# A change to a kernel

A Trainium2 kernel in raw Bass. Each change is traced through the code before it is run; then its result is given, and at the end why.

## The kernel

This version passes the check below. Parts that the changes do not touch are left out, as marked.

~~~python
from contextlib import ExitStack
import concourse.bass as bass
from concourse import mybir
ALU = mybir.AluOpType
ACT = mybir.ActivationFunctionType
AX_X = mybir.AxisListType.X
F32 = mybir.dt.float32
BF16 = mybir.dt.bfloat16
I32 = mybir.dt.int32
DVE_ENGINE = mybir.EngineType.DVE
PE_ENGINE = mybir.EngineType.PE
ACT_ENGINE = mybir.EngineType.Activation
SP_ENGINE = mybir.EngineType.SP
P = 128
TILES = 4
GE = TILES * P
SG = 4
SE = SG * GE
W = 64
EPS = 1e-5
NEWTON = 3
NEWTON_START = 0x5f375a86
RSTD_STEPS = 3 + 3 * NEWTON
BT = 4
XCH = 2
RING = 4
PAIR = 2
PE2 = PAIR * GE
EF_LAG, MSG_LAG, H_LAG, SUM_LAG, ADD_LAG, SUPER_LAG = 1, 2, 3, 3, 4, 6
RAW, RAW_BEFORE = 8, 4
ORDER = [0, 2, 1, 3]
SRC_AT = 7
W1, IDS = W + 1, 13
# ... lines 34 to 40 stand in the diff
    SUPERS = 1 + E // SE
    G = SUPERS * SG
    SHARED = SUPERS * SE - E
    PAIRS = G // PAIR
    BODY = 4
    SLOTS = PAIR * BODY
    TURNS = SUPERS // 2
    SPAN_TABLES = 4
# ... lines 49 to 54 stand in the diff
    LAST = N - FULL * BN
    BLOCKS = [(P, BT)] * FULL + [(LAST, 1)]
    CHUNKS = FULL // XCH
    JOBS = BLOCKS + [(P, BT)] * RAW_BEFORE
    ZERO = -(-(N + W) // len(BLOCKS))
    assert C == P and F == 64 and E % SE and SUPERS % 2 == 0 and P < G <= 2 * P
    assert FULL % XCH == 0 and 0 < LAST <= P and 0 < SHARED <= GE
    assert TILES * C == BT * C and BT * C == BN and RAW == 2 * SG == SLOTS and RAW_BEFORE == SG
    table = nc.dram_tensor("node_table", (N, C), F32).ap()
    spans_dram = nc.dram_tensor("spans_dram", (G, 2), I32).ap()
    with ExitStack() as ctx:
        def sb(name, shape, dt=F32):
            return ctx.enter_context(nc.sbuf_tensor(name, shape, dt))
        def psum(name, shape):
            return ctx.enter_context(nc.psum_tensor(name, shape, F32))
        def sem(name):
            return ctx.enter_context(nc.semaphore(name))
        ident = sb("ident", [P, P])
        window_ids = sb("window_ids", [P, W])
        split_ids = sb("split_ids", [P, W1 // IDS, IDS + 1])
        we1 = sb("we1", [P, C])
        we2 = sb("we2", [P, C])
        wn1 = sb("wn1", [P, 2, C])
        wn2 = sb("wn2", [P, C])
        be1_c, be2_c, wt_c, bt_c = (sb(n, [P, 1]) for n in ("be1_c", "be2_c", "wt_c", "bt_c"))
        bn1_all = sb("bn1_all", [P, C])
        bn2_all = sb("bn2_all", [P, C])
        x_sb = sb("x_sb", [P, len(BLOCKS), BT * C])
        staged_own = sb("staged_own", [P, 3, BT * C])
        raw_own = sb("raw_own", [P, RAW - RAW_BEFORE, GE])
        acc = sb("acc", [P, 2, N + W])
        sums, counts = acc[:, 0, :], acc[:, 1, :]
        zero_c = sb("zero_c", [P, 1])
        src_rows = sb("src_rows", [P, 2, GE], I32)
        dst_rows = sb("dst_rows", [P, 2, GE], I32)
        span_f = sb("span_f", [P, 2, 2])
        span_i = sb("span_i", [P, 2, 2], I32)
        src_e = sb("src_e", [P, G, TILES], I32)
        raw_e = sb("raw_e", [P, RAW, TILES], I32)
        dst_e = sb("dst_e", [P, G, TILES])
        own_edges = sb("own_edges", [P, TILES])
        dst_more = sb("dst_more", [P, TILES])
        spans = sb("spans", [1, G, 2], I32)
        widths = sb("widths", [1, G])
        widest = sb("widest", [1, SUPERS], I32)
        widest_all = sb("widest_all", [1, 1], I32)
        least_from = sb("least_from", [1, 2, 2 * SUPERS])
        lowest = sb("lowest", [1, SUPERS], I32)
        ea = [sb(f"ea{i}", [P, SG, TILES * F]) for i in range(2)]
        ew = [sb(f"ew{i}", [P, SG, GE]) for i in range(2)]
        eaT = sb("eaT", [P, 2, PAIR * 2 * P])
        h1 = sb("h1", [P, 2, PE2])
        tw = sb("tw", [P, 2, PE2])
# ... lines 108 to 113 stand in the diff
        found = sb("found", [P, BODY, PAIR, 2, W])
        hits_more = sb("hits_more", [P, W])
        ids_f = h[:, 0:4, :].rearrange("p (a b) e -> p a b e", a=2)
        table_sb = ([h1[:, b // 2, b % 2 * GE:(b % 2 + 1) * GE] for b in range(RING)] + [tw[:, 0, 0:GE]]
                    + [gathered[:, b, :] for b in range(SLOTS)])
        raw_rows = ([h[:, SLOTS - RAW_BEFORE + g, :] for g in range(RAW_BEFORE)]
                    + [raw_own[:, g, :] for g in range(RAW - RAW_BEFORE)])
        raw_pairs = [h[:, 4:6, :], h[:, 6:8, :], raw_own[:, 0:2, :], raw_own[:, 2:4, :]]
        xT = efw[:, :, :].rearrange("p a (b t n) -> p (a b) t n", b=2, t=BT)
        staged_sums, staged_counts = staged_own[:, 0, :], staged_own[:, 1, :]
        y_rows = staged_own[:, 2, :].rearrange("p (t c) -> p t c", c=C)
        psH = psum("psH", [P, 2, GE])
        psT = psum("psT", [P, PAIR * 2 * P])
        psS = psum("psS", [P, 512])
        psE = psum("psE", [P, 2, GE])
        psM = psum("psM", [P, PAIR, GE])
        sums_at = [psS[:, 0:PAIR * W], psS[:, 512 - PAIR * W:512]]
        pair_sums = psS[:, :].rearrange("p (a w) -> p a w", w=W)[:, 0:512 // W:512 // W - 1, :]
        y_ps = psS[:, PAIR * W:PAIR * W + 2 * C]
        last_banks = [psS[:, 0:PAIR * W], psM[:, 0, 0:PAIR * W]]
        last_sums = [last_banks[q][:, q * W:(q + 1) * W] for q in range(PAIR)]
        xT_banks = [psT[:, :], psS[:, :]]
        table_banks = [psE[:, 0, :], psE[:, 1, :], psM[:, 0, :], psM[:, 1, :]]
        end_banks = [psT[:, 0:C], psE[:, 1, 0:C], psH[:, 0, 0:C], psH[:, 1, 0:C]]
        ids_banks = [[psH[:, 0, :], psH[:, 1, :]], [psM[:, 0, :], psM[:, 1, :]]]
        raw_bank = psS[:, :]
        raw_xT = onehot[:, 1, :, :].rearrange("p t w -> p (t w)")[:, 0:GE]
        wn1_in, weights_in, late_in, src_in, dst_in = (
            sem(n) for n in ("wn1_in", "weights_in", "late_in", "src_in", "dst_in"))
        x_in = [sem(f"x_in{i}") for i in range(CHUNKS + 1)]
        table_out = [sem(f"table_out{i}") for i in range(3)]
        span_out, spans_in = sem("span_out"), sem("spans_in")
        ea_in = [sem(f"ea_in{i}") for i in range(BODY)]
        ew_in = [sem(f"ew_in{i}") for i in range(BODY)]
        raw_e_in = [sem(f"raw_e_in{i}") for i in range(3)]
        raw_in = [sem(f"raw_in{i}") for i in range(RAW)]
# ... lines 150 to 156 stand in the diff
        xT_ps, xT_ready, table_ps, table_ready = (sem(n) for n in ("xT_ps", "xT_ready", "table_ps", "table_ready"))
        raw_xT_ps, raw_xT_ready, raw_ps, raw_ready = (
            sem(n) for n in ("raw_xT_ps", "raw_xT_ready", "raw_ps", "raw_ready"))
        own_ready, own_step = sem("own_ready"), sem("own_step")
        src_cast, dst_cast = sem("src_cast"), sem("dst_cast")
        dst_shifted, dst_kept = sem("dst_shifted"), sem("dst_kept")
        src_ps, dst_ps, src_e_ready, dst_e_ready = (
            sem(n) for n in ("src_ps", "dst_ps", "src_e_ready", "dst_e_ready"))
        span_found, span_ready, spans_ready = (sem(n) for n in ("span_found", "span_ready", "spans_ready"))
        eaT_ps, eaT_ready, h1_ps, h1_ready, tw_ready = (
            sem(n) for n in ("eaT_ps", "eaT_ready", "h1_ps", "h1_ready", "tw_ready"))
        ef_ps, efw_ready, msg_ps, pre_ready, h_ready = (
            sem(n) for n in ("ef_ps", "efw_ready", "msg_ps", "pre_ready", "h_ready"))
        onehot_ready, hits_ready, last_counted = (sem(n) for n in ("onehot_ready", "hits_ready", "last_counted"))
        sum_ps, sums_ready, acc_added, y_copied = (
            sem(n) for n in ("sum_ps", "sums_ready", "acc_added", "y_copied"))
        last_pre, last_h = sem("last_pre"), sem("last_h")
        more_first, more_onehot, more_moved, more_hits, more_counted, more_sum, more_added = (
            sem(n) for n in ("more_first", "more_onehot", "more_moved", "more_hits", "more_counted", "more_sum",
                             "more_added"))
        staged, lowest_step, mean_var_ready = sem("staged"), sem("lowest_step"), sem("mean_var_ready")
        end_ps, end_y = sem("end_ps"), sem("end_y")
        mean_var = sb("mean_var", [P, BT + 1, 2])
        var, half, rstd, shift = (sb(n, [P, BT + 1]) for n in ("var", "half", "rstd", "shift"))
        bits = sb("bits", [P, BT + 1], I32)
        class Room:
            def __init__(self, name, rows, n, at, free, bank, sums, counts, y, x_at):
                self.rows, self.bank, self.sums, self.counts, self.y, self.x_at = rows, bank, sums, counts, y, x_at
                self.at = at
                self.stats = sb(f"{name}_stats", [rows, n, 6])
                self.y_ps, self.y_ready, self.stats_ready, self.moments_ready = (
                    sem(f"{name}_{what}") for what in ("y_ps", "y_ready", "stats_ready", "moments_ready"))
                self.rstd_step, self.shift_ready, self.y_done = (
                    sem(f"{name}_{what}") for what in ("rstd_step", "shift_ready", "y_done"))
# ... lines 191 to 193 left out
        full = Room("full", P, BT, at=slice(0, BT), free=1, bank=psM[:, 0, :], sums=staged_sums, counts=staged_counts, y=y_rows,
                    x_at=lambda b, t, n: x_sb[:, bass.ds(b, 1), t * C:(t + n) * C]
                    .rearrange("p a (t c) -> p (a t) c", c=C))
        last = Room("last", LAST, 1, at=slice(BT, BT + 1), free=0, bank=psE[:, 0, :], sums=sums[:, FULL * BN:N], counts=counts[:, FULL * BN:N],
                    y=tiled(x_sb[0:LAST, FULL, 0:C]), x_at=lambda b, t, n: tiled(x_sb[0:LAST, FULL, t * C:(t + n) * C]))
        block = ctx.enter_context(nc.Block())
        def by_block(a):
            return a[0:FULL * BN].rearrange("(b p t) c -> p b (t c)", p=P, t=BT), a[FULL * BN:N]
        x_blocks, x_last = by_block(x)
        out_blocks, out_last = by_block(out)
        table_blocks, table_last = by_block(table)
# ... lines 205 to 207 left out
        def wait_table(eng):
            for r, n in enumerate((RING, RING, len(BLOCKS) - 2 * RING)):
# ... lines 210 to 228 left out
        def main_loop(eng, engine, step, finish, end, held):
# ... lines 230 to 235 left out
            most = nc.values_load(widest_all[0:1, 0:1], engines=(engine,), min_val=0, max_val=N - 1)
            with eng.If(most < W):
# ... lines 238 to 265 left out
        def lowest_of(engine, i):
            return nc.values_load(lowest[0:1, bass.ds(i * 2 - 2, 1)], engines=(engine,), min_val=0, max_val=N - 1)
        def finish_one(eng, blocks, low, work, last):
            b = eng.snap(blocks, min_val=0, max_val=FULL)
            with eng.If(low - b * BN >= BN):
                work(eng.snap(blocks, min_val=0, max_val=FULL - 1))
                if last:
                    eng.reg_add(blocks, blocks, 1)
        def widest_of(engine, m):
            return nc.values_load(widest[0:1, bass.ds(m, 1)], engines=(engine,), min_val=0, max_val=N - 1)
        def span_of(engine, g):
            return (nc.values_load(spans[0:1, bass.ds(g, 1), 0], engines=(engine,), min_val=0, max_val=N - 1),
                    nc.values_load(spans[0:1, bass.ds(g, 1), 1], engines=(engine,), min_val=0, max_val=N - 1))
        def least_of(engine, g):
            return nc.values_load_multi_w_load_instructions(
                spans[0:1, bass.ds(g, PAIR), 0], engines=(engine,), min_val=0, max_val=N - 1,
                skip_runtime_bounds_check_because="the least of the group's nodes, which the inputs bound")[1]
        def by_group(a):
            return [a[E - SE:E].rearrange("(g e) -> g e", e=GE),
                    a[0:(P - SG) * GE].rearrange("(g e) -> g e", e=GE),
                    a[(P - SG) * GE:(G - SG) * GE].rearrange("(g e) -> g e", e=GE)]
        col, row = "(c a) -> c a", "(a c) -> a c"
        loads_first = [(wn1[:, :, :], Wn1.rearrange("(a k) c -> k a c", k=P)),
                       (bn1_all[:, :], bn1.rearrange(row, a=1).to_broadcast([P, C]))]
# ... lines 290 to 293 left out
        loads_late = [(wn2[:, :], Wn2), (bn2_all[:, :], bn2.rearrange(row, a=1).to_broadcast([P, C]))]
        N_WEIGHTS = len(loads_act) + len(loads_sp)
        @block.sync
        def _(sp):
            def load_x(c):
                sp.dma_start(x_sb[:, c * XCH:(c + 1) * XCH, :],
                             x_blocks[:, c * XCH:(c + 1) * XCH, :]).then_inc(x_in[c], 16)
            def load_rows(tile, a, landed):
                last, first, second = by_group(a)
                for to, of in ((tile[0:SG, 0, :], last), (tile[SG:P, 0, :], first), (tile[0:ROWS[1], 1, :], second)):
                    sp.dma_start(to, of).then_inc(landed, 16)
            def edges_of(n):
                return (E - SE if n < 2 else (n // 2 - 1) * SE) + n % 2 * PE2
            def load_edges(n):
                sp.dma_start(ea[n // 2 % 2][:, n % 2 * PAIR:(n % 2 + 1) * PAIR, :],
                             edge_attr[bass.ds(edges_of(n), PE2), :].rearrange("(g p j) f -> p g (j f)", p=P, j=TILES))\
                    .then_inc(ea_in[n % BODY], 16)
            def load_weights_of(n):
                sp.dma_start(ew[n // 2 % 2][:, n % 2 * PAIR:(n % 2 + 1) * PAIR, :].rearrange("p g e -> p (g e)"),
                             edge_weight[bass.ds(edges_of(n), PE2)].rearrange("(a e) -> a e", a=1).to_broadcast([P, PE2]))\
                    .then_inc(ew_in[n % BODY], 16)
            def load_raw_e(n, a, b):
                part = src[E - SE:E] if a < SG else src[0:SE]
                sp.dma_start(raw_e[:, a:b, :], part.rearrange("(g p j) -> p g j", p=P, j=TILES)
                             [:, a % SG:(b - 1) % SG + 1, :]).then_inc(raw_e_in[n], 16)
            load_raw_e(0, 0, 2)
            for c in range(CHUNKS):
                load_x(c)
                if c == 1:
                    load_raw_e(1, 2, 4)
                if c == 3:
                    load_raw_e(2, 4, 8)
                    load_rows(src_rows, src, src_in)
            sp.dma_start(x_sb[0:LAST, FULL, 0:C], x_last).then_inc(x_in[CHUNKS], 16)
            load_rows(dst_rows, dst, dst_in)
            for to, of in loads_sp:
                sp.dma_start(to, of).then_inc(weights_in, 16)
            for b, (rows, n) in enumerate(BLOCKS):
                sp.wait_ge(table_ready, b + 1)
                sp.dma_start(table_blocks[:, b, :] if b < FULL else table_last,
                             table_sb[b][0:rows, 0:n * C]).then_inc(table_out[min(b // RING, 2)], 16)
                if b == RING:
                    load_edges(0)
                    load_edges(1)
            load_weights_of(0)
            load_weights_of(1)
            sp.wait_ge(span_ready, 2)
            for r in range(2):
                sp.dma_start(spans_dram[r * P:r * P + ROWS[r], :], span_i[0:ROWS[r], r, :]).then_inc(span_out, 16)
            load_edges(2)
            load_edges(3)
            sp.wait_ge(span_out, 32)
            sp.dma_start(spans[:, :, :], spans_dram.rearrange("(a g) k -> a g k", a=1)).then_inc(spans_in, 16)
            for to, of in loads_late:
# ... lines 348 to 353 stand in the diff
                    return
                if f == 0 and at == 0:
# ... lines 356 to 376 stand in the diff
            sp.dma_start(out_last, x_sb[0:LAST, FULL, 0:C]).then_inc(y_out, 16)
        @block.gpsimd
        def _(pool):
            pool.memset(ident[:, :], 0.0).then_inc(ident_ready, 1)
            pool.wait_ge(ident_ready, 1)
            pool.affine_select(out=ident[:, :], in_=ident[:, :], compare_op=ALU.not_equal, fill=1.0,
                               base=0, pattern=[[-1, P]], channel_multiplier=1).then_inc(ident_ready, 1)
            pool.iota(window_ids[:, :], pattern=[[1, W]], base=0, channel_multiplier=0,
                      allow_small_or_imprecise_dtypes=True).then_inc(window_ids_ready, 1)
            pool.iota(split_ids[:, :, :], pattern=[[IDS, W1 // IDS], [1, IDS + 1]], base=0, channel_multiplier=0,
                      allow_small_or_imprecise_dtypes=True).then_inc(window_ids_ready, 1)
            pool.memset(zero_c[:, :], 0.0).then_inc(zero_ready, 1)
            pool.memset(own_edges[:, :], float(N)).then_inc(own_step, 1)
            pool.wait_ge(own_step, 1)
            pool.affine_select(out=own_edges[:, :], in_=own_edges[:, :], compare_op=ALU.is_gt, fill=-1.0,
                               base=LAST_EDGES, pattern=[[-1, TILES]], channel_multiplier=-TILES).then_inc(own_ready, 1)
            def gather_rows(to, rows, index, landed, by=16):
                pool.indirect_dma_start(to, None, rows, bass.IndirectOffsetOnAxis(index, 0)).then_inc(landed, by)
            for g in range(RAW):
                if g % 2 == 0 and g <= SG:
                    pool.wait_ge(raw_e_in[g // 2], 16)
                for t in range(TILES):
# ... lines 399 to 406 stand in the diff
                    pool.nop(nofuse=True)
                elif p >= RAW // PAIR + BODY:
                    pool.wait_ge(pre_ready, p - (BODY - 1))
# ... lines 410 to 424 stand in the diff
            for to, of in loads_first:
                act.dma_start(to, of).then_inc(wn1_in, 16)
            for to, of in loads_act:
                act.dma_start(to, of).then_inc(weights_in, 16)
            act.wait_ge(zero_ready, 1)
            nc.scalar.activation(shift[:, 0:1], zero_c[:, :], ACT.Sigmoid).then_inc(full.y_done, 1)
            def zero_counts(b):
                at = slice(b * ZERO, min(N + W, (b + 1) * ZERO))
                nc.scalar.activation(counts[:, at], zero_c[:, :].to_broadcast([P, at.stop - at.start]), ACT.Copy)\
                    .then_inc(tables_zero, 1)
            for b, (rows, n) in enumerate(JOBS):
                act.wait_ge(xT_ps, b + 1)
                wait(act, table_ps, b - (RING - 1))
                nc.scalar.activation(xT[:, b % RING, 0:n, 0:rows],
                                     xT_banks[b % 2].rearrange("p (t n) -> p t n", t=BT)[:, 0:n, 0:rows],
                                     ACT.Copy).then_inc(xT_ready, 1)
                if b < len(BLOCKS):
                    zero_counts(b)
            act.wait_ge(weights_in, 16 * N_WEIGHTS)
            blocks = count_blocks(act, "act_blocks")
            act_staged = count_blocks(act, "act_staged")
            def copy_sums(g, k):
                act.wait_ge(sum_ps, g + 1)
                nc.scalar.activation(found[:, k % BODY, :, 0, :], pair_sums, ACT.Copy).then_inc(sums_ready, 1)
            def place_rows(p):
                f = FETCHED.index(p)
                act.wait_ge(rows_in[f % 2], (f // 2 + 1) * (16 * P))
                act.wait_ge(pre_ready, p - (BODY - 1))
                nc.scalar.activation(gathered[:, p % BODY * PAIR + PAIR - 1, (TILES - 1) * C:TILES * C],
                                     fetched[:, f % 2, :], ACT.Copy).then_inc(placed, 1)
            def relu(at):
                return nc.scalar.activation(at, at, ACT.Relu)
# ... lines 457 to 466 stand in the diff
            def step(i, k):
                s = i * BODY + k
                if s >= PAIRS + 2:
                    if s == PAIRS + 2:
                        last_step((PAIRS - 1) % BODY * PAIR)
                    return
                if live(i, k, ADD_LAG):
                    copy_sums(s - ADD_LAG, k - ADD_LAG)
                if TILE < k <= TILE + BT // 2 and 1 <= i < TURNS:
                    finish_one(act, blocks, low["now"], lambda b: copy_tiles((k - TILE - 1) * 2), False)
                if live(i, k, H_LAG):
                    g = s - H_LAG
                    at = g % BODY * PAIR
                    act.wait_ge(pre_ready, g + 1)
                    relu(h[:, at:at + PAIR, :].rearrange("p q e -> p (q e)")).then_inc(h_ready, 1)
                if s - 1 in FETCHED:
                    place_rows(s - 1)
                if live(i, k, 0):
                    act.wait_ge(eaT_ps, s + 1)
                    nc.scalar.activation(eaT[:, k % 2, :], psT[:, :], ACT.Copy).then_inc(eaT_ready, 1)
                if s < RAW - RAW_BEFORE - 1:
                    copy_raw(s)
                if s == 0:
                    act.wait_ge(table_out[0], 16 * RING)
                    relu_h1(s)
                if s == 1:
                    act.wait_ge(table_out[1], 16 * RING)
                if live(i, k, 0):
                    if s < BODY:
# ... lines 496 to 501 left out
                if s == RAW - RAW_BEFORE - 2:
# ... lines 503 to 528 left out
            def store_block(b):
                act.wait_ge(full.y_done, b * BT + (BT + full.free))
                act.dma_start(out_blocks[:, bass.ds(b, 1), :], x_sb[:, bass.ds(b, 1), :]).then_inc(y_out, 16)
            def stage(b):
                for to, of in ((staged_counts, counts), (staged_sums, sums)):
                    nc.scalar.activation(to.rearrange("c (t p) -> c t p", t=BT),
                                         of[:, bass.ds(b * BN, BN)].rearrange("c (p t) -> c t p", t=BT), ACT.Copy)\
                        .then_inc(staged, 1)
            def finish(i, k):
                if k == STAGE and 1 <= i <= TURNS:
                    low["before"] = low.get("now")
                if k == STAGE and 1 <= i < TURNS:
                    act.wait_ge(acc_added, (i * BODY - ADD_LAG + 1) * PAIR)
# ... lines 542 to 547 left out
            b = act.snap(blocks, min_val=0, max_val=FULL)
            with act.If(b < FULL):
                b = act.snap(blocks, min_val=0, max_val=FULL - 1)
# ... lines 551 to 557 left out
        def _(pe):
            def transpose_ids(a, b):
                rows = ids_f[0:ROWS[b], a, b, :].rearrange("g (p j) -> g j p", j=TILES)
                for q, j in enumerate(ORDER):
# ... lines 562 to 564 left out
            def transpose_x(b):
# ... lines 566 to 571 left out
                of = x_sb[0:rows, b, :] if b < len(BLOCKS) else raw_rows[b - len(BLOCKS)]
                for q in range(n):
                    mm = nc.tensor.transpose(xT_banks[b % 2][:, q * P:q * P + rows],
                                             of[:, q * C:(q + 1) * C], ident[0:rows, 0:rows])
# ... lines 576 to 604 left out
            def more_windows(m, s, k, wide):
                with pe.If(wide >= W):
                    wait(pe, efw_ready, upto(s - EF_LAG))
                    if isinstance(m, int) and m == SUPERS - 1:
                        pe.wait_ge(last_h, 1 + TILES)
                    else:
                        pe.wait_ge(h_ready, s - (SUPER_LAG - 2))
                    for q in range(SG):
                        lo, hi = span_of(PE_ENGINE, m * SG + q)
                        with pe.If(hi - lo >= W):
                            with pe.Fori(lo + W, hi + 1, W):
                                pe.reg_add(windows, windows, 1)
                                n = pe.snap(windows, min_val=1)
                                pe.wait_ge(more_onehot, n)
                                for t in range(TILES):
                                    mm = nc.tensor.matmul(psE[:, 0, 0:W],
# ... lines 621 to 635 left out
            def add_up_both(to, k, q, t):
                hot = onehot[:, (k - SUM_LAG) % 2, :, 0:W].rearrange("p (a t) w -> p t a w", a=PAIR)[:, t, :, :]
                return nc.tensor.matmul(to, h[:, (k - SUM_LAG) % BODY * PAIR + q, t * C:(t + 1) * C], hot,
                                        start=(t == 0), stop=(t == TILES - 1))
            def step(i, k):
# ... lines 641 to 667 left out
                if live(i, k, MSG_LAG):
# ... lines 669 to 674 left out
                    for q in range(PAIR):
                        for t in range(TILES):
                            of = slice((t * PAIR + q) * P, (t * PAIR + q + 1) * P)
                            mm = nc.tensor.matmul(psM[:, q, t * P:(t + 1) * P], efw[:, (k - MSG_LAG) % 2, of],
                                                  wn1[:, 1, :], start=True, stop=True)
                    mm.then_inc(msg_ps, 1)
                if raw and k == SUM_LAG:
                    pe.wait_ge(raw_ready, RAW - RAW_BEFORE)
# ... lines 683 to 695 left out
                if live(i, k, EF_LAG):
                    if raw and k == EF_LAG:
                        pe.wait_ge(table_ready, len(JOBS))
                        pe.wait_ge(h1_ready, 1)
                    if isinstance(i, int) and s - EF_LAG == PAIRS - 1:
                        pe.wait_ge(h1_ready, PAIRS)
                    for r in range(2):
                        mm = nc.tensor.matmul(psE[:, r, :], we2[:, :], h1[:, (k - EF_LAG) % 2, r * GE:(r + 1) * GE],
                                              start=True, stop=True)
                    mm.then_inc(ef_ps, 1)
                if raw and k == 1:
                    raw_product(1)
                if raw and k == 2:
                    raw_transposes(3)
            def sums_step(i, k, s):
                if live(i, k, SUM_LAG) and not (isinstance(i, int) and s - SUM_LAG == PAIRS - 1):
                    pe.wait_ge(h_ready, s - SUM_LAG + 1)
                if TILE <= k < TILE + BT // 2 and not (isinstance(i, int) and not 1 <= i < TURNS):
                    finish_one(pe, blocks, low["now"], lambda b: node_tiles(b, (k - TILE) * 2), k > TILE)
                if live(i, k, SUM_LAG):
                    g = s - SUM_LAG
                    if isinstance(i, int) and g == PAIRS - 1:
                        sum_last(k)
                    else:
                        for q in range(PAIR):
                            for t in range(TILES):
                                mm = add_up_both(sums_at[q], k, q, t)
                        mm.then_inc(sum_ps, 1)
            def sum_last(k):
# ... lines 725 to 733 stand in the diff
                pe.wait_ge(last_counted, 2 * PAIR)
                nc.tensor.matmul(last.bank[0:LAST, 0:C], counts[:, FULL * BN:N], bn2_all[:, :], start=True, stop=False)
                b = pe.snap(blocks, min_val=0, max_val=FULL)
                with pe.If(b < FULL):
                    b = pe.snap(blocks, min_val=0, max_val=FULL - 1)
                    pe.wait_ge(staged, b * 2 + 1)
                    pe.nop(nofuse=True)
                    for t in range(BT):
                        nc.tensor.matmul(end_banks[t], staged_counts[:, t * P:(t + 1) * P], bn2_all[:, :],
                                         start=True, stop=False)
            def follow_gathers(s, part):
                p = s - MSG_LAG
                if isinstance(p, int) and RAW // PAIR <= p < PAIRS - 1:
                    pe.wait_ge(gather_in[p % BODY][part], p // BODY * (16 * PART[part]))
            def raw_transposes(n):
                pe.wait_ge(raw_in[RAW_BEFORE + n], 16 * TILES)
                wait(pe, raw_ready, n)
                for q in range(TILES):
                    mm = nc.tensor.transpose(raw_bank[:, q * P:(q + 1) * P],
                                             raw_rows[RAW_BEFORE + n][:, q * C:(q + 1) * C], ident[:, :])
                mm.then_inc(raw_xT_ps, 1)
            def raw_product(n):
                pe.wait_ge(raw_xT_ready, n + 1)
                for q in range(TILES):
                    mm = nc.tensor.matmul(raw_bank[:, q * P:(q + 1) * P], raw_xT[:, q * P:(q + 1) * P],
                                          wn1[:, 0, :], start=True, stop=True)
                mm.then_inc(raw_ps, 1)
            def finish(i, k):
                pass
# ... lines 763 to 769 left out
            def end():
                if checked[PE_ENGINE]:
                    multiply_counts()
                pe.wait_ge(last_pre, 1 + TILES)
                pe.wait_ge(acc_added, G)
                nc.tensor.matmul(last.bank[0:LAST, 0:C], sums[:, FULL * BN:N], wn2[:, :], start=False, stop=True)\
                    .then_inc(last.y_ps, 1)
                b = pe.snap(blocks, min_val=0, max_val=FULL)
                with pe.If(b < FULL):
                    b = pe.snap(blocks, min_val=0, max_val=FULL - 1)
# ... lines 780 to 790 left out
        def _(dve):
# ... lines 792 to 797 left out
            def find_spans(b):
                for n, op in enumerate((ALU.min, ALU.max)):
# ... lines 800 to 814 left out
            def find_lowest():
# ... lines 816 to 818 left out
                nc.vector.memset(least_from[:, :, :], float(N)).then_inc(lowest_step, 1)
# ... lines 820 to 834 left out
            def ids_part(b):
                if b == 5:
                    dve.wait_ge(src_in, 48)
                    for r in range(2):
                        cast(0, src_rows, r, src_cast)
                if b in (8, 9):
                    dve.wait_ge(src_ps, b - 7)
                    spread(src_e, 0, b - 8, src_e_ready)
# ... lines 843 to 867 left out
            def dst_of(g):
                return dst_e[:, bass.ds(g, 1), :].rearrange("p a t -> p (a t)")
            def find_hits(to, dst_at):
                tiles = to.shape[1]
                return nc.vector.tensor_tensor(
                    to, window_ids[:, :].rearrange("p (a w) -> p a w", a=1).to_broadcast([P, tiles, W]),
                    dst_at.rearrange("p (t a) -> p t a", a=1).to_broadcast([P, tiles, W]), ALU.is_equal)
            def add_tiles(to, hot):
                return nc.vector.tensor_reduce(to, hot.rearrange("p t w -> p w t"), AX_X, ALU.add)
            def add_at(to, lo, what):
                at = to[:, bass.ds(lo, W)]
                return nc.vector.tensor_tensor(at, at, what, ALU.add)
            def add_found(lo, place, q):
                at = acc[:, :, bass.ds(lo, W)]
                return nc.vector.tensor_tensor(at, at, found[:, place, q, :, :], ALU.add)
            def more_windows(m, s, wide):
                with dve.If(wide >= W):
                    dve.wait_ge(acc_added, upto(s - ADD_LAG) * PAIR)
                    if isinstance(s, int) and s > PAIRS + 1:
                        dve.wait_ge(last_counted, 2 * PAIR)
                    for q in range(SG):
                        lo, hi = span_of(DVE_ENGINE, m * SG + q)
                        with dve.If(hi - lo >= W):
                            dve.reg_add(wide_groups, wide_groups, 1)
                            nc.vector.tensor_scalar(dst_more[:, :], dst_of(m * SG + q), -float(W), None, ALU.add)\
                                .then_inc(more_first, 1)
                            dve.wait_ge(more_first, dve.snap(wide_groups, min_val=1))
                            dve.nop(nofuse=True)
                            with dve.Fori(lo + W, hi + 1, W) as at:
                                dve.reg_add(windows, windows, 1)
                                n = dve.snap(windows, min_val=1)
                                find_hits(onehot_more[:, :, :], dst_more[:, :]).then_inc(more_onehot, 1)
                                dve.wait_ge(more_onehot, n)
                                nc.vector.tensor_scalar(dst_more[:, :], dst_more[:, :], -float(W), None, ALU.add)\
# ... lines 902 to 906 left out
                                add_at(sums, at, psE[:, 0, 0:W]).then_inc(more_added, 1)
# ... lines 908 to 911 left out
            def make_pre(to, of, rows):
                return nc.vector.tensor_tensor(to, of, rows, ALU.add)
# ... lines 914 to 920 left out
            def hits(g, k):
                dve.wait_ge(onehot_ready, (g + 1) * PAIR)
                nc.vector.tensor_reduce(
                    found[:, (k - MSG_LAG) % BODY, :, 1, :],
                    onehot[:, (k - MSG_LAG) % 2, :, 0:W].rearrange("p (q t) w -> p q w t", q=PAIR), AX_X, ALU.add)\
# ... lines 926 to 932 left out
            def pre(g, i, k):
# ... lines 934 to 936 left out
                if isinstance(g, int) and g < RAW // PAIR:
                    rows = raw_pairs[g]
                    if g < RAW_BEFORE // PAIR:
                        dve.wait_ge(table_ready, len(BLOCKS) + (g + 1) * PAIR)
                    else:
                        dve.wait_ge(raw_ready, (g + 1) * PAIR - RAW_BEFORE)
                else:
                    rows = gathered[:, at, :]
                    for part in range(2):
                        dve.wait_ge(gather_in[place][part], (i - 1 if k < MSG_LAG else i) * (16 * PART[part]))
                make_pre(h[:, at, :], psM[:, :, :], rows).then_inc(pre_ready, 1)
            def step(i, k):
                s = i * BODY + k
                if isinstance(i, int) and s == RAW - RAW_BEFORE - 1:
# ... lines 951 to 958 left out
                if live(i, k, ADD_LAG):
# ... lines 960 to 962 left out
                    wait(dve, acc_added, g * PAIR)
                    add_found(lows[0], (k - ADD_LAG) % BODY, 0).then_inc(acc_added, 1)
# ... lines 965 to 969 left out
                if live(i, k, ADD_LAG):
                    g = s - ADD_LAG
                    dve.wait_ge(acc_added, g * PAIR + 1)
                    add_found(lows[1], (k - ADD_LAG) % BODY, 1).then_inc(acc_added, 1)
# ... lines 974 to 976 left out
                if isinstance(i, int) and s == PAIRS:
                    dve.wait_ge(sum_ps, PAIRS - 2)
# ... lines 979 to 994 left out
                    pre(s - MSG_LAG, i, k)
                if isinstance(i, int) and s == 2:
                    add_raw_bias(2)
                if live(i, k, EF_LAG):
                    if isinstance(i, int) and s < ADD_LAG:
                        dve.wait_ge(tw_ready, s - EF_LAG + 1)
                    second_layer(s - EF_LAG, k)
                if isinstance(i, int) and s == 1:
                    add_raw_bias(1)
                    find_lowest()
                if k < BODY - 1 and live(i, k + 1, ADD_LAG):
                    ahead[k + 1] = least_of(DVE_ENGINE, (s + 1 - ADD_LAG) * PAIR)
            last_lows = {}
            def last_step(s):
                at = (PAIRS - 1) % BODY * PAIR
                if s == PAIRS + 1:
                    g = s - ADD_LAG
                    dve.wait_ge(sums_ready, g + 1)
                    for q in range(PAIR):
                        dve.wait_ge(acc_added, g * PAIR + q)
                        add_found(last_lows[g][q], g % BODY, q).then_inc(acc_added, 1)
                    dve.wait_ge(hits_ready, PAIRS)
                    for n in range(2 * PAIR):
                        if n == 0:
                            dve.wait_ge(acc_added, (g + 1) * PAIR)
                        else:
                            dve.wait_ge(last_counted, n)
                        g, q = PAIRS - 2 + n // PAIR, n % PAIR
                        add_at(counts, last_lows[g][q], found[:, g % BODY, q, 1, :]).then_inc(last_counted, 1)
# ... lines 1024 to 1050 stand in the diff
                dve.wait_ge(own_ready, 1)
                nc.vector.tensor_tensor(last_dst, last_dst, own_edges[:, :].rearrange("p (a b) -> p b a", a=2), ALU.min)\
                    .then_inc(dst_kept, 1)
            def add_raw_bias(n):
                dve.wait_ge(raw_ps, n + 1)
                add_bias(raw_rows[RAW_BEFORE + n], raw_bank).then_inc(raw_ready, 1)
            blocks = count_blocks(dve, "dve_blocks")
            def stage_one(b, to, of):
                nc.vector.tensor_copy(to.rearrange("c (t p) -> c t p", t=BT),
                                      of[:, bass.ds(b * BN, BN)].rearrange("c (p t) -> c t p", t=BT))\
                    .then_inc(staged, 1)
            def stage(b):
                stage_one(b, staged_counts, counts)
                stage_one(b, staged_sums, sums)
            def stage_first_counts():
                b = dve.snap(blocks, min_val=0, max_val=FULL)
                with dve.If(b < FULL):
                    dve.wait_ge(last_counted, 2 * PAIR)
                    dve.nop(nofuse=True)
                    stage_one(dve.snap(blocks, min_val=0, max_val=FULL - 1), staged_counts, counts)
            def make_y(room, b, n, product):
                nc.vector.scalar_tensor_tensor(room.y, room.x_at(b, 0, n), 2.0, product,
                                               ALU.mult, ALU.add).then_inc(room.y_ready, 1)
                dve.wait_ge(room.y_ready, b + 1)
                dve.nop(nofuse=True)
                for t in range(n):
                    nc.vector.bn_stats(room.stats[:, t, :], room.y[:, t, :]).then_inc(room.stats_ready, 1)
            def moments(room, b, n):
                dve.wait_ge(room.stats_ready, b * n + n)
                dve.nop(nofuse=True)
# ... lines 1081 to 1146 left out
            def end():
                dve.wait_ge(acc_added, G)
                b = dve.snap(blocks, min_val=0, max_val=FULL)
                with dve.If(b < FULL):
                    b = dve.snap(blocks, min_val=0, max_val=FULL - 1)
# ... lines 1152 to 1189 left out
def kernel(**inputs):
# ... lines 1191 to 1196 left out
    for name in _INS:
        a = _np.ascontiguousarray(inputs[name])
# ... lines 1199 to 1205 left out
~~~

## The check

Each version is built for the chip and then run in the instruction-level simulator with its race detector on. The run must end, and the outputs must be finite and agree with the reference within bounds. A version can fail by a data race, a semaphore race, a deadlock, NaN or inf, wrong values, a read of memory that it has not written, or a refusal by the build. The simulator fills memory that was never written with NaN and refuses most reads of bytes that still belong to an earlier tile. The race detector takes semaphore waits and drains, with what follows from them, as order. Queue order serves between TensorE's matmuls and transposes, except in the row-tile case below; on another engine it does not order a compute instruction's write after an earlier compute instruction's read, whatever the distance. It also counts as data races, when nothing orders them, two engines on one PSUM bank and 32-partition quadrant, reads included; two matmuls from different row tiles of one tiling mode into one bank and quadrant; and two Pool instructions in which different Q7 cores both read or both write the same 16 partitions, the cores being counted from each operand's start partition. A wait on an engine's compute instruction covers its earlier compute instructions. Most reads of SBUF or PSUM bytes last written under another tensor's name are refused, padding included.

## Change 1, to the kernel above

~~~diff
--- before.py
+++ after.py
@@ -34,7 +34,8 @@
 PART = (6, PAIR * TILES - 6)
 CLOSE_FROM = 20
 FETCH_ROWS, FETCH_STEPS = 13, 10
-FETCHED = list(range(17, 98, FETCH_STEPS))
+FETCHED = list(range(17, 78, FETCH_STEPS))
+LAST_FROM = FETCHED[-1] + 4
 def gnn_kernel(nc, x, src, dst, edge_attr, edge_weight, We1, be1, We2, be2, Wt, bt, Wn1, bn1, Wn2, bn2, out):
     N, C = x.shape
     E, F = edge_attr.shape
@@ -49,6 +50,7 @@
     SUFFIX_STEPS = next(n for n in range(16) if 1 << n >= SUPERS)
     STEPS = PAIRS + SUPER_LAG - 1
     LAST_EDGES = GE - SHARED
+    LAST_ROWS = [(t, p) for t in range(TILES) for p in range(-(-(LAST_EDGES - ORDER[t]) // TILES))]
     ROWS = [P, G - P]
     BN = BT * P
     FULL = N // BN
@@ -108,6 +110,7 @@
         efw = sb("efw", [P, 2, PE2])
         gathered = sb("gathered", [P, SLOTS, GE])
         fetched = sb("fetched", [P, 2, C])
+        last_rows = raw_own[:, RAW - RAW_BEFORE - 1, :]
         h = sb("h", [P, SLOTS, GE])
         onehot = sb("onehot", [P, 2, PAIR * TILES, W1])
         onehot_more = sb("onehot_more", [P, TILES, W])
@@ -150,7 +153,8 @@
         gather_in = [[sem(f"gather_in{i}_{part}") for part in range(2)] for i in range(BODY)]
         rows_in = [sem(f"rows_in{i}") for i in range(2)]
         placed = sem("placed")
-        last_gather_in = [sem(f"last_gather_in{i}") for i in range(1 + TILES)]
+        last_gather_in = [sem(f"last_gather_in{i}") for i in range(TILES)]
+        last_rows_in = sem("last_rows_in")
         y_out = sem("y_out")
         ident_ready, zero_ready, window_ids_ready, tables_zero = (
             sem(n) for n in ("ident_ready", "zero_ready", "window_ids_ready", "tables_zero"))
@@ -348,6 +352,11 @@
                 sp.dma_start(to, of).then_inc(late_in, 16)
             load_weights_of(2)
             load_weights_of(3)
+            def numbers_of(g, t, parts):
+                return nc.values_load_multi_w_load_instructions(
+                    src_rows[g % P:g % P + 1, g // P, :].rearrange("a (p j) -> a j p", j=TILES)
+                    [:, ORDER[t], parts.start:parts.stop], engines=(SP_ENGINE,), min_val=0, max_val=N - 1,
+                    skip_runtime_bounds_check_because="the edge's source node, which the inputs bound")[1]
             def fetch_rows(n):
                 f, at = divmod(n - (FETCHED[0] - FETCH_STEPS + 4), FETCH_STEPS)
                 if not 0 <= f < len(FETCHED) or at * FETCH_ROWS >= P:
@@ -356,21 +365,28 @@
                     wait_table(sp)
                 if at == 0 and f > 1:
                     sp.wait_ge(placed, f - 1)
-                g = FETCHED[f] * PAIR + PAIR - 1
                 parts = range(at * FETCH_ROWS, min((at + 1) * FETCH_ROWS, P))
-                rows = nc.values_load_multi_w_load_instructions(
-                    src_rows[g % P:g % P + 1, g // P, :].rearrange("a (p j) -> a j p", j=TILES)
-                    [:, ORDER[TILES - 1], parts.start:parts.stop], engines=(SP_ENGINE,), min_val=0, max_val=N - 1,
-                    skip_runtime_bounds_check_because="the edge's source node, which the inputs bound")[1]
+                rows = numbers_of(FETCHED[f] * PAIR + PAIR - 1, TILES - 1, parts)
                 for part, row in zip(parts, rows):
                     sp.dma_start(fetched[part:part + 1, f % 2, :], table[bass.ds(row, 1), :])\
                         .then_inc(rows_in[f % 2], 16)
+            def fetch_last(n):
+                wanted = LAST_ROWS[max(0, n - LAST_FROM) * FETCH_ROWS:max(0, n - LAST_FROM + 1) * FETCH_ROWS]
+                for t in range(TILES):
+                    parts = [part for of, part in wanted if of == t]
+                    if not parts:
+                        continue
+                    rows = numbers_of(G - 1, t, range(parts[0], parts[-1] + 1))
+                    for part, row in zip(parts, rows):
+                        sp.dma_start(last_rows[part:part + 1, t * C:(t + 1) * C], table[bass.ds(row, 1), :])\
+                            .then_inc(last_rows_in, 16)
             for n in range(BODY, PAIRS):
                 sp.wait_ge(eaT_ps, n - BODY + 1)
                 load_edges(n)
                 if n == BODY:
                     sp.wait_ge(src_in, 48)
                 fetch_rows(n)
+                fetch_last(n)
                 sp.wait_ge(tw_ready, n - BODY + 1)
                 load_weights_of(n)
             sp.wait_ge(last.y_done, 1)
@@ -399,8 +415,6 @@
                     gather_rows(raw_rows[g][:, t * C:(t + 1) * C], x, raw_e[:, g, ORDER[t]:ORDER[t] + 1], raw_in[g])
             pool.wait_ge(src_e_ready, 2)
             wait_table(pool)
-            def last_rows(t):
-                return -(-(LAST_EDGES - ORDER[t]) // TILES)
             for p in range(RAW // PAIR, PAIRS):
                 if p >= CLOSE_FROM:
                     pool.wait_ge(pre_ready, p - 1)
@@ -410,15 +424,14 @@
                     pool.nop(nofuse=True)
                 for q in range(PAIR):
                     for t in range(TILES):
-                        if p in FETCHED and q * TILES + t == PAIR * TILES - 1:
+                        if (p in FETCHED and q * TILES + t == PAIR * TILES - 1) or p * PAIR + q == G - 1:
                             continue
                         if p < PAIRS - 1:
                             landed = gather_in[p % BODY][0 if q * TILES + t < PART[0] else 1]
                         else:
-                            landed = last_gather_in[0 if q == 0 else 1 + t]
-                        rows = last_rows(t) if p * PAIR + q == G - 1 else P
-                        gather_rows(gathered[0:rows, p % BODY * PAIR + q, t * C:(t + 1) * C], table,
-                                    src_e[0:rows, p * PAIR + q, t:t + 1], landed,
+                            landed = last_gather_in[t]
+                        gather_rows(gathered[:, p % BODY * PAIR + q, t * C:(t + 1) * C], table,
+                                    src_e[:, p * PAIR + q, t:t + 1], landed,
                                     32 if p in FETCHED and q * TILES + t == PAIR * TILES - 2 else 16)
         @block.scalar
         def _(act):
@@ -457,10 +470,10 @@
             def last_step(at):
                 copy_sums(PAIRS - 2, PAIRS - 2)
                 act.wait_ge(last_pre, 1)
-                relu(h[:, at, :]).then_inc(last_h, 1)
+                relu(h[:, at + 1, :]).then_inc(last_h, 1)
                 for t in range(TILES):
                     act.wait_ge(last_pre, 2 + t)
-                    relu(h[:, at + 1, t * C:(t + 1) * C]).then_inc(last_h, 1)
+                    relu(h[:, at, t * C:(t + 1) * C]).then_inc(last_h, 1)
             def copy_raw(n):
                 act.wait_ge(raw_xT_ps, n + 1)
                 nc.scalar.activation(raw_xT, raw_bank, ACT.Copy).then_inc(raw_xT_ready, 1)
@@ -725,9 +738,9 @@
                 if not checked[PE_ENGINE]:
                     multiply_counts()
                 pe.wait_ge(sums_ready, PAIRS - 1)
-                for q in range(PAIR):
+                for q in reversed(range(PAIR)):
                     for t in range(TILES):
-                        pe.wait_ge(last_h, 1 if q == 0 else 2 + t)
+                        pe.wait_ge(last_h, 1 if q else 2 + t)
                         mm = add_up_both(last_banks[q], k, q, t)
                     mm.then_inc(sum_ps, 1)
             def multiply_counts():
@@ -1024,27 +1037,27 @@
                     if not checked[DVE_ENGINE]:
                         stage_first_counts()
                     dve.wait_ge(msg_ps, PAIRS)
-                    dve.wait_ge(last_gather_in[0], 16 * TILES)
-                    make_pre(h[:, at, :], psM[:, 0, :], gathered[:, at, :]).then_inc(last_pre, 1)
+                    dve.wait_ge(last_rows_in, 16 * len(LAST_ROWS))
+                    make_pre(h[:, at + 1, :], psM[:, 1, :], last_rows).then_inc(last_pre, 1)
                     for t in range(TILES // 2):
-                        pre_tile(at + 1, t)
+                        pre_tile(at, t)
                 if s == PAIRS + 2:
                     dve.wait_ge(sums_ready, PAIRS - 1)
                     for q in range(PAIR):
                         add_sums(PAIRS - 2, q, found[:, (PAIRS - 2) % BODY, q, 0, :])
                     for t in range(TILES // 2, TILES):
-                        pre_tile(at + 1, t)
+                        pre_tile(at, t)
                 if s == PAIRS + 3:
-                    for q in range(PAIR):
-                        dve.wait_ge(sum_ps, PAIRS + q)
-                        add_sums(PAIRS - 1, q, last_sums[q])
-            def add_sums(g, q, of):
-                dve.wait_ge(acc_added, g * PAIR + q)
+                    for n, q in enumerate(reversed(range(PAIR))):
+                        dve.wait_ge(sum_ps, PAIRS + n)
+                        add_sums(PAIRS - 1, q, last_sums[q], n)
+            def add_sums(g, q, of, n=None):
+                dve.wait_ge(acc_added, g * PAIR + (q if n is None else n))
                 add_at(sums, last_lows[g][q], of).then_inc(acc_added, 1)
             def pre_tile(at, t):
                 of = slice(t * C, (t + 1) * C)
-                dve.wait_ge(last_gather_in[1 + t], 16)
-                make_pre(h[:, at, of], psM[:, 1, of], gathered[:, at, of]).then_inc(last_pre, 1)
+                dve.wait_ge(last_gather_in[t], 16)
+                make_pre(h[:, at, of], psM[:, 0, of], gathered[:, at, of]).then_inc(last_pre, 1)
             def keep_own_edges():
                 last_dst = dst_of(G - 1).rearrange("p (b a) -> p b a", a=2)
                 dve.wait_ge(dst_e_ready, 2)
~~~

### Trace

1. The hunks, in order.
 - Constants: `FETCHED` becomes 17, 27, …, 77 (seven entries, formerly nine); `LAST_FROM` is 77 + 4 = 81. `LAST_ROWS` is a list of (tile, partition).
 - Tensors: `last_rows` is `raw_own[:, RAW - RAW_BEFORE - 1, :]`, i.e. `raw_own[:, 3, :]`.
 - Semaphores: `last_gather_in` goes from 5 to 4; `last_rows_in` is new.
 - Sync: `numbers_of` is factored out; `fetch_last` writes `last_rows` row by row.
 - Pool: group G-1 is no longer gathered; G-2's tiles use `last_gather_in[t]`.
 - Scalar `last_step`: `relu` over `h[:, at + 1]` whole, then `h[:, at]` by tile.
 - PE `sum_last`: q runs 1, 0, with the `last_h` thresholds swapped.
 - DVE: the q = 1 `make_pre` comes first, from `psM[:, 1, :]` and `last_rows`; `pre_tile` now reads `psM[:, 0, of]`; `add_sums` takes a position n.

2. `FETCHED`. The first fetch of f is at n = 11 + 10f. For f = 6 that is n = 71 to 80, ten steps of at most 13 rows: 9·13 + 11 = 128. The new list starts at n = 81, so the two never share a step. For p = 87 and 97 the Pool now issues all eight gathers with 16 each; for a fetched p, slot 6 still adds 32 in place of the skipped slot 7. The `gather_in` totals are unchanged at 96 and 32 per pair.

3. `fetch_last` slicing. For n = 80: `[0:0]`, empty. For n = 81: `[0:13]`; n = 82: `[13:26]`. Does the list run out of steps before `16 * len(LAST_ROWS)` is reached? The old last fetch, f = 8, ran n = 91 to 100, and `place_rows` waits for all 128 rows, so PAIRS exceeds 100. `SUPERS % 2 == 0` makes PAIRS = 2·SUPERS a multiple of 4, so PAIRS is at least 104. Steps 81 to 103 carry at least 23·13 = 299 rows. `len(LAST_ROWS)` equals LAST_EDGES (the four residues partition it), which is at most 511. E is not printed, so coverage cannot be proved for every size; nothing printed shows a shortage.

4. Indices. `numbers_of(G - 1, t, …)` reads `src_rows[(G-1) % P, (G-1) // P]` at p·4 + ORDER[t]. Since P < G ≤ 2P, the row is G-129 in column 1, below ROWS[1]. The row count per tile is the formula of the removed `last_rows(t)`. SP has waited `src_in` 48 at n = 4. A slice spanning two tiles is split by t, and each part is contiguous.

5. Who wrote `last_rows` beforehand? The raw gathers fill all 128 partitions of `raw_rows[7]`, which is `raw_own[:, 3, :]`, the same tensor name. Partitions past the fetched ones keep finite raw rows. `keep_own_edges` sets those edges' destinations to at most -1, so their one-hot is zero. No NaN arises here.

6. Does the DMA at n = 81 race with old readers of `raw_own[:, 3, :]`? The last reader is `make_pre` for pair 3. SP waits `eaT_ps` 78, the transpose of PE step 77. PE has by then waited `h_ready` for pairs near 74 in `sums_step`; ACT raises that after `pre_ready`, and DVE raises that on the `make_pre`. The chain covers pair 3, so this access is ordered. The reader waits for the full `last_rows_in` count, so the shared semaphore is met only when all rows have landed; the Trainium skill's DMA page says a full count is the only safe one, and here the count is the sum over all DMAs.

7. Pool's last pair: q = 0 gives one gather per tile, each on its own `last_gather_in[t]`, waited at 16 by `pre_tile`. q = 1 is skipped. Counts agree.

8. `last_pre` and `last_h`. DVE: the first increment is for `h[:, at + 1, :]`, then tiles 0, 1 of `h[:, at]` at s = PAIRS + 1, and tiles 2, 3 at s = PAIRS + 2. ACT follows the same order: `last_h` 1 is for q = 1, 2 + t for q = 0 tile t. PE: q = 1 waits 1, q = 0 waits 2 + t. The `h` operands are ordered.

9. Accumulation. `add_sums(PAIRS - 1, 1, …, 0)` waits `acc_added` 2·(PAIRS-1), then q = 0 waits one more; `sum_ps` PAIRS belongs to q = 1 and PAIRS + 1 to q = 0. Consistent.

10. Destinations of `sum_last`. The unchanged line is `last_banks = [psS[:, 0:PAIR * W], psM[:, 0, 0:PAIR * W]]`. So `add_up_both(last_banks[1], …)` writes `psM[:, 0, 0:128]`, all four quadrants of that bank, and t = 0 has `start=True`. In the old order q = 1 came second, behind `last_h` 2 or more, after group q = 0's whole pre had consumed `psM[:, 0, :]`; only `psM[:, 1]` was still being read. What is still live in `psM[:, 0]` now?

11. `pre_tile` reads `psM[:, 0, of]` for t = 0 to 3, the messages of group G-2. DVE issues these after `make_pre(h[:, at + 1, :], psM[:, 1, :], last_rows).then_inc(last_pre, 1)`. That increment alone releases ACT's first `relu`, hence `last_h` 1, hence PE's four q = 1 matmuls, which all wait `1 if q else 2 + t`, i.e. 1.

12. Does any other PE wait cover the `pre_tile` reads? `pe.wait_ge(sums_ready, PAIRS - 1)` is raised by ACT's `copy_sums(PAIRS - 2, …)`, which stands before ACT's `last_pre` waits. `multiply_counts` waits `last_counted` 2·PAIR, raised on DVE before the q = 1 pre. The `last_h` 2 + t waits, which would cover the reads, come only in the q = 0 pass, after the q = 1 matmuls have been issued. So `last_h` 1 is the strongest order, and it covers DVE only through the first `last_pre`.

13. Concretely: DVE finishes the q = 1 pre; ACT rectifies; PE writes `psM[:, 0, 0:128]`. DVE meanwhile waits `last_gather_in[0]` and reads `psM[:, 0, 0:128]` for tile 0; it reads tiles 2 and 3 only after `sums_ready` and two `add_sums`. Nothing orders PE's write against any of these reads. The Trainium skill's PSUM page says two engines on one bank and quadrant at once raise `PSUM_COLLISION`; tiles 1 to 3 conflict by bank, and tile 0 also by bytes. If PE wins, tile 0's messages are overwritten too, giving wrong sums, but the unordered pair exists on every schedule.

14. q = 0 into `psS[:, 0:128]` follows `sums_ready` PAIRS - 1, which covers ACT's reads of `pair_sums`; that bank is clean.

15. Ranking: the bank `psM[:, 0]` conflict, PE write against DVE reads, is unordered in every run and lies on the main path. Wrong values are a possible consequence of the same fault, and the row-capacity question in step 3 is open but has nothing printed against it. The forecast is a data race between `sum_last`'s q = 1 matmuls and `pre_tile`.

Verdict before the run: it fails with a data race (chance of passing: 4 in 100).

### Result

The version failed with a data race.

~~~text
PsumBankConflict: PSUM bank conflict (core 0): PE WRITE(psM) and the earlier DVE READ(psM) both use PSUM bank 6, partitions 0-31, and nothing orders them: the earlier instruction is DVE instruction #1649 and engine PE is only synchronized with DVE instructions through #1647.
Prior Instruction I-29137 : DVE TensorTensor wait:S[last_gather_in1]>=16 out=[dt.float32@h_set+3200:[[4096, 128], [1, 128]]] in=[dt.float32@psM_set+128:[[1024, 128], [1, 128]], dt.float32@gathered_set+3200:[[4096, 128], [1, 128]]] op=AluOpType.add  update:S[last_pre]++1
Current Instruction I-20375 :  PE Matmult wait:S[last_h]>=1 out=[dt.float32@psM_set:[[1024, 128], [1, 128]]] in=[dt.float32@onehot_set+520:[[1040, 128], [260, 2], [1, 64]], dt.float32@h_set+3584:[[4096, 128], [1, 128]]] start_tensor_calc=True stop_tensor_calc=False tile_size=(128, 128) tile_position=(0, 0) 
~~~

## Trying a fix

Steps 10 to 13 found this: bank 6 is `psM[:, 0, :]`, and DVE #1649 is `pre_tile`'s tile 1 (`last_gather_in1`), past PE's #1647. A repair can give q = 1 a bank already consumed at `last_h` 1; `psM[:, 1, :]` is, and the new order stays.

~~~diff
--- before.py
+++ after.py
@@ -134,5 +134,5 @@
         pair_sums = psS[:, :].rearrange("p (a w) -> p a w", w=W)[:, 0:512 // W:512 // W - 1, :]
         y_ps = psS[:, PAIR * W:PAIR * W + 2 * C]
-        last_banks = [psS[:, 0:PAIR * W], psM[:, 0, 0:PAIR * W]]
+        last_banks = [psS[:, 0:PAIR * W], psM[:, 1, 0:PAIR * W]]
         last_sums = [last_banks[q][:, q * W:(q + 1) * W] for q in range(PAIR)]
         xT_banks = [psT[:, :], psS[:, :]]
~~~

The q = 1 pre is the last printed reader of `psM[:, 1, :]`, and `last_pre` 1 followed by `last_h` 1 orders that read before PE's write. `last_sums` follows `last_banks`, so DVE reads the new place. `full.bank` and `end_banks` avoid this bank. Counts and space stay the same. The remaining risk is a left-out user of the bank, or a fault in the new row fetches that the report hid; both seem small. Chance of passing: 88 in 100.

The patched version passed the check.

The run confirms that the q = 1 sums may go to `psM[:, 1, :]` and that the new row fetches pass at the tested size; the patched version was not run on a chip. It is a cure: the write now follows the last printed read of its bank's old messages; that no left-out line conflicts on that bank rests on the passing run. The order of the groups and every fetch stay, and no printed overlap is given up. Holding q = 1 for `last_h` 1 + TILES would also order it, so moving the bank was not the only repair; but q = 1 would then wait for every rectified tile of q = 0, against the new order.

## Why change 1 failed

The rule is that two engines may not use one PSUM bank and quadrant without order between them, whichever columns they touch; the check and the Trainium skill's PSUM page state it. Before the change the wait for `last_h` 1 stood on the pre that had read the whole target bank. By that page a chip is harmed when the accesses overlap; an early PE write also destroys tile 0's messages (not run).

The trace in hindsight. Steps 10 to 13 decided it, and they hold: they set the unchanged `last_banks` against the new order and found the strongest wait too weak. The message shows a tile that shares the bank but not the bytes.

Step 3 left open whether `fetch_last` has enough steps, because E is not printed; the patched version has the same `fetch_last` and the same full-count wait, and its run ended, so that count was met at the size tested. Step 6 leaned on PE lines left out for the place of `eaT_ps`, with a margin of some seventy pairs.

To carry over. When a change swaps the order of two groups, recheck every PSUM bank that is reused: the waits before the first write must cover all earlier accesses by other engines to that bank in the quadrants written, at whatever columns.
